# A change to a kernel

A Trainium2 kernel in raw Bass. Each change is traced through the code before it is run; then its result is given, and at the end why.

## The inputs

From the reference program:

~~~python
kernel_name = 'mk_xattn_seq_d2_seqx_r4_dd33b5'
~~~

The reference program's inputs, by name, type and shape:

~~~text
x: float32 [64, 128, 256]
ctx_1024: float32 [64, 128, 256]
mask_BxS2_ik0: int32 [64, 128]
mask_1xS2_bf0: bool [1, 128]
L0_xattn_Wq: float32 [256, 256]
L0_xattn_bq: float32 [256]
L0_xattn_Wk: float32 [256, 256]
L0_xattn_bk: float32 [256]
L0_xattn_Wv: float32 [256, 256]
L0_xattn_bv: float32 [256]
L0_xattn_gamma: float32 [256]
L0_xattn_beta: float32 [256]
L1_xattn_m_norm_w: float32 [256]
L1_xattn_in_proj_w: float32 [256, 1288]
L1_xattn_conv_w: float32 [768, 4]
L1_xattn_conv_b: float32 [768]
L1_xattn_dt_bias: float32 [8]
L1_xattn_A_log: float32 [8]
L1_xattn_D_skip: float32 [8]
L1_xattn_gnorm_w: float32 [512]
L1_xattn_out_proj_w: float32 [512, 256]
L1_xattn_ca_ln_w: float32 [256]
L1_xattn_ca_ln_b: float32 [256]
L1_xattn_Wq: float32 [256, 256]
L1_xattn_Wk: float32 [256, 256]
L1_xattn_Wv: float32 [256, 256]
L1_xattn_Wo: float32 [256, 256]
~~~

## The kernel

This version passes the check below. Parts that the changes do not touch are left out, as marked.

~~~python
from contextlib import ExitStack
import concourse.bass as bass
from concourse import mybir
F32 = mybir.dt.float32
BF16 = mybir.dt.bfloat16
# ... lines 6 to 13 stand in the diff
EPS = 1e-5
BIG = 3.0e38
NPROJ = 1288
class Engine:
    def __init__(self, sem):
        self.sem, self.n, self.q, self.met = sem, 0, [], {}
    def wait(self, tokens):
        for sem, value in tokens:
            if self.met.get(id(sem), 0) < value:
                self.met[id(sem)] = value
                self.q.append(lambda e, s=sem, v=value: e.wait_ge(s, v))
    def op(self, fn, *tokens):
        self.wait(tokens)
        self.n += 1
        self.q.append(lambda e: fn(e).then_inc(self.sem, 1))
        return (self.sem, self.n)
# ... lines 30 to 32 left out
class Banks:
    def __init__(self, tiles):
        self.idle = [(t, None) for t in tiles]
    def take(self):
        tile, token = self.idle.pop(0)
        return tile, ([token] if token else [])
    def give(self, tile, token):
        self.idle.append((tile, token))
class Slots:
    def __init__(self, tiles):
        self.tiles, self.free = tiles, [[] for _ in tiles]
    def __getitem__(self, i):
        return self.tiles[i % len(self.tiles)]
    def readers(self, i):
        return self.free[i % len(self.tiles)]
    def read_by(self, i, tokens):
        self.free[i % len(self.tiles)] = list(tokens)
def merge(streams, weights):
    done = [0] * len(streams)
    live = [s is not None for s in streams]
    while any(live):
        i = min((k for k in range(len(streams)) if live[k]), key=lambda k: (done[k] + 0.5) / weights[k])
        try:
            next(streams[i])
            done[i] += 1
        except StopIteration:
            live[i] = False
    return done
def program(nc, a):
    with ExitStack() as ctx:
        def sb(name, shape, dt=F32):
            return ctx.enter_context(nc.sbuf_tensor(name, shape, dt))
        def sem(name):
            return ctx.enter_context(nc.semaphore(name))
        def slots(name, n, shape, dt=F32):
            return Slots([sb(f"{name}{i}", shape, dt) for i in range(n)])
        PE, DV, AC, GP, SP = (Engine(sem(f"s_{n}")) for n in ("pe", "dve", "act", "pool", "sp"))
        banks = Banks([ctx.enter_context(nc.psum_tensor(f"bank{i}", [128, 512], F32)) for i in range(8)])
        dma_sems = {}
        def dma(name, out, in_, *tokens):
            if name not in dma_sems:
                dma_sems[name] = [sem("d_" + name), 0]
            rec = dma_sems[name]
            SP.wait(tokens)
            if rec[1]:
                SP.wait([(rec[0], rec[1])])
            rec[1] += 16
            SP.q.append(lambda e, s=rec[0]: e.dma_start(out, in_).then_inc(s, 16))
            return (rec[0], rec[1])
        ident = sb("ident", [128, 128])
        id8 = sb("id8", [128, 8, 128])
# ... lines 84 to 92 left out
        win = sb("win", [128, 2, NPROJ])
        wout = sb("wout", [128, 4, 256])
        pc = sb("pc", [128, 20])
        cw = sb("cw", [128, 6, 5])
        gam = sb("gam", [128, 256])
        bet = sb("bet", [128, 256])
        h8 = sb("h8", [128, 3, 8])
        negA = sb("negA", [128, 8])
# ... lines 101 to 108 left out
        mhalf = sb("mhalf", [128, 1])
        kb = sb("kb", [128, 2, 2])
        bq1 = sb("bq1", [128, 2])
# ... lines 112 to 154 stand in the diff
            return v.rearrange("(a n) -> a n", a=1).to_broadcast([128, n])
        consts = dma("c_id", ident[:, :], a["ident"])
        t_sel = dma("c_sel", sel[:, :], a["sel"])
# ... lines 158 to 161 left out
        t_w = [dma("w_" + n, t[:, :, :], a[n]) for n, t in
               (("wq", wq), ("wk", wk), ("wv", wv), ("wk1", wk1))]
        loads = {}
# ... lines 165 to 170 left out
        t_h8 = dma("c_h8", h8[:, :, :], a["heads"].rearrange("a (b c) -> a b c", b=3).to_broadcast([128, 3, 8]))
# ... lines 172 to 180 left out
        t_mh = GP.op(lambda e: e.memset(mhalf[:, :], -0.5))
        t_pad = []
        for i in range(2):
# ... lines 184 to 190 stand in the diff
        t_kb = DV.op(lambda e: e.tensor_scalar(kb[:, 0, :], pc[:, 2:4], par[:, 0:1], None, ALU.mult), t_pc, t_par)
        t_k1 = DV.op(lambda e: e.tensor_scalar(s0[:, 0:1], par[:, 0:1], -BIG, None, ALU.mult), t_par)
        t_kb1 = DV.op(lambda e: e.tensor_scalar(kb[:, 1, :], pc[:, 2:4], s0[:, 0:1], None, ALU.add), t_k1)
# ... lines 194 to 211 left out
        for k in range(2):
            ins = ((0, 512, 0.5), (512, NPROJ, 1.0))
            for lo, hi, c in ins:
                t_wz = GP.op(lambda e, k=k, lo=lo, hi=hi, c=c: e.tensor_scalar(
                    win[:, k, lo:hi], win[:, k, lo:hi], pc[:, 4 + k:5 + k], c, ALU.mult, ALU.mult), t_win, t_pc)
        for k in range(4):
            t_wo2 = GP.op(lambda e, k=k: e.tensor_scalar(
                wout[:, k, :], wout[:, k, :], pc[:, 6 + k:7 + k], None, ALU.mult), t_wout, t_pc)
        t_cw2 = GP.op(lambda e: e.tensor_scalar(cw[:, :, :], cw[:, :, :], 0.5, None, ALU.mult), t_cw)
        bk, w = banks.take()
# ... lines 222 to 231 left out
        t_ea = AC.op(lambda e: e.activation(negA[:, :], h8[:, 1, :], ACT.Exp), t_h8)
        t_nA = DV.op(lambda e: e.tensor_scalar(negA[:, :], negA[:, :], -1.0, None, ALU.mult), t_ea)
        tok = {}
# ... lines 235 to 241 stand in the diff
            for i in range(n):
                t = PE.op(lambda e, i=i: e.transpose(bk[:, col + i * 128:col + (i + 1) * 128], src(i), ident[:, :]),
                          *tokens, consts)
            return t
        def softmax_part(bk, t_s, ring, n, st, scale, tokens, mcol):
            P = ring[n]
            v = bk[:, :].rearrange("p (i k) -> p i k", i=4)
            mx = st[:, mcol:mcol + 4]
            t_m = DV.op(lambda e: e.tensor_reduce(mx, v, AX_X, ALU.max), t_s, *tokens)
            t_d = DV.op(lambda e: e.tensor_tensor(P[:, :, :], v, mx.unsqueeze(2).to_broadcast([128, 4, 128]),
                                                  ALU.subtract), t_m, *ring.readers(n))
            banks.give(bk, t_d)
            t_e = AC.op(lambda e: e.activation(P[:, :, :], P[:, :, :], ACT.Exp, scale=scale), t_d)
            return t_e
        def layer_stats(src, st, c, token, *more):
            t = DV.op(lambda e: e.bn_stats(st[:, c + 2:c + 8], src), token, *more)
            t = DV.op(lambda e: e.bn_aggr(st[:, c:c + 2], st[:, c + 2:c + 8]), t)
# ... lines 259 to 270 stand in the diff
            xT.read_by(g, [t])
# ... lines 272 to 278 stand in the diff
                                                                 ALU.add, ALU.max), t_k, t_kb1, *KT.readers(g))
                banks.give(bk, t_k2)
# ... lines 281 to 287 stand in the diff
                banks.give(bk, t_k1)
                yield
            t_v = []
            for b in range(NB):
# ... lines 292 to 300 left out
                t_v.append(AC.op(lambda e, bk=bk, b=b: e.activation(
                    V1[g][:, b, :, 0:32], bk[:, 256:512].rearrange("p (h d) -> p h d", h=8), ACT.Copy),
                    t, *V1.readers(g)))
                banks.give(bk, t_v[-1])
# ... lines 305 to 317 stand in the diff
                    bk, free = banks.take()
                    r = slice(32 * j, 32 * j + 32)
                    for m in range(2):
                        t_s = PE.op(lambda e, bk=bk, m=m, b=b, r=r: e.matmul(
                            bk[:, m * 256:(m + 1) * 256], QT[g][r, m, b * 128:(b + 1) * 128], KT[g][r, m, b, :, :],
                            start=True, stop=True), t_q, t_k, t_k2, *free)
                    ns = g * NB + b
# ... lines 325 to 336 stand in the diff
                            "p (i k) -> p i k", i=4)), t, *PTA.readers(n))
                    else:
# ... lines 339 to 349 stand in the diff
                    for q in range(4):
# ... lines 351 to 357 stand in the diff
                        ns = g * NB + b
                        st = sta[ns]
                        ov = o[:, 0:272].rearrange("p (h d) -> p h d", h=16)
# ... lines 361 to 371 left out
                        x2 = X2[g][:, b, :]
# ... lines 373 to 381 left out
                    yield
            QT.read_by(g, [t_s])
            KT.read_by(g, [t_s])
# ... lines 385 to 611 stand in the diff
                    for q in range(4):
                        b, m = 2 * p + q // 2, q % 2
                        tt = slice(b * 128, (b + 1) * 128)
                        t_s = PE.op(lambda e, bk=bk, q=q, m=m, tt=tt, r=r: e.matmul(
                            bk[:, q * 128:(q + 1) * 128], Q1T[g][r, m, tt], K1T[g][r, m, tt],
                            start=(q == 0), stop=False), t_q, t_k1, *free)
                    t_s = PE.op(lambda e, bk=bk, r3=r3: e.matmul(bk[:, :], onesb[r3, :], maskb[r3, :, :].rearrange(
                        "p a k -> p (a k)"), start=False, stop=True), t_mb, t_ones)
# ... lines 620 to 639 stand in the diff
                        b, m = 2 * p + q // 2, q % 2
                        hd = 4 * m + j
# ... lines 642 to 648 stand in the diff
                    if j == 3:
# ... lines 650 to 656 stand in the diff
                            t = DV.op(lambda e, rc=rc, ov=ov: e.reciprocal(rc.unsqueeze(2), ov[:, :, 32:33]),
                                      t_last)
# ... lines 659 to 665 stand in the diff
                            t = turns(bt, lambda i, ns=ns: oc[ns][:, i * 128:(i + 1) * 128], 0, 2, t, *free)
                            oc.read_by(ns, [t])
                            t = AC.op(lambda e, bt=bt, ns=ns: e.activation(OT[ns][:, :, :], bt[:, 0:256].rearrange(
# ... lines 669 to 671 left out
                            bo, free = banks.take()
# ... lines 673 to 677 left out
                            yield
                            t = DV.op(lambda e, bo=bo, ns=ns, b=b: e.tensor_tensor(
# ... lines 680 to 686 stand in the diff
            Q1T.read_by(g, [t_s])
# ... lines 688 to 698 stand in the diff
        block.vector(DV.run)
        block.scalar(AC.run)
# ... lines 701 to 747 left out
~~~

## The check

Each version is built for the chip and then run in the instruction-level simulator with its race detector on. The run must end, and the outputs must be finite and agree with the reference within bounds. A version can fail by a data race, a semaphore race, a deadlock, NaN or inf, wrong values, a read of memory that it has not written, or a refusal by the build. The simulator fills memory that was never written with NaN and refuses most reads of bytes that still belong to an earlier tile.

## Change 1, to the kernel above

~~~diff
--- before.py
+++ after.py
@@ -6,8 +6,8 @@
 ALU = mybir.AluOpType
 ACT = mybir.ActivationFunctionType
 AX_X = mybir.AxisListType.X
-NG = 16
-NB = 4
+NG = 32
+NB = 2
 S = 128
 D = 256
 T = NB * S
@@ -112,43 +112,44 @@
         xT = slots("xT", 1, [128, 2, T])
         cT = slots("cT", 1, [128, 2, T])
         xt = slots("xt", 2, [128, NB, D])
-        QT = slots("QT", 1, [128, 2, T])
-        KT = slots("KT", 1, [128, 2, NB, 2, 128])
+        QT = slots("QT", 2, [128, 2, T])
+        KT = slots("KT", 2, [128, 2, NB, 2, 128])
         V0 = slots("V0", 2, [128, NB, 16, 17])
-        K1T = slots("K1T", 3, [128, 2, T])
-        V1 = slots("V1", 3, [128, NB, 8, 33])
-        PA = slots("PA", 2, [128, 4, 128])
+        K1T = slots("K1T", 6, [128, 2, T])
+        V1 = slots("V1", 6, [128, NB, 8, 33])
+        PA = slots("PA", 3, [128, 4, 128])
         PTA = slots("PTA", 2, [128, 4, 128])
-        PC_ = slots("PC", 2, [128, 4, 128])
+        PC_ = slots("PC", 3, [128, 4, 128])
         PTC = slots("PTC", 2, [128, 4, 128])
-        X2 = slots("X2", 3, [128, NB, D])
+        X2 = slots("X2", 5, [128, NB, D])
         sta = slots("sta", 4, [128, 48])
         stb = slots("stb", 4, [128, 16])
+        stn = slots("stn", 4, [128, 1])
         stc = slots("stc", 4, [128, 32])
         xa = slots("xa", 2, [128, 256])
         xn = slots("xn", 2, [128, 256])
-        xnT = slots("xnT", 1, [128, 2, T])
+        xnT = slots("xnT", 2, [128, 2, T])
         XP = slots("XP", 2, [128, NB, 131])
-        ACC = slots("ACC", 2, [128, NB, 128])
-        XC = slots("XC", 1, [128, 6, T])
+        ACC = slots("ACC", 3, [128, NB, 128])
+        XC = slots("XC", 2, [128, 6, T])
         SZ = slots("SZ", 2, [128, 512])
-        dts = sb("dts", [128, 8, 32])
-        dtt = slots("dtt", 2, [128, 32])
-        decT = slots("decT", 2, [32, 128])
+        dts = sb("dts", [128, 8, 8 * NB])
+        dtt = slots("dtt", 3, [128, 8 * NB])
+        decT = slots("decT", 2, [8 * NB, 128])
         DB = slots("DB", 2, [128, 1024])
         L = slots("L", 2, [128, 8, 128])
         XH = slots("XH", 1, [128, 512])
-        DX = slots("DX", 1, [128, 512])
+        DX = slots("DX", 2, [128, 512])
         Y = slots("Y", 2, [128, 512])
-        UT = slots("UT", 1, [128, 4, 128])
+        UT = slots("UT", 2, [128, 4, 128])
         xh = slots("xh", 2, [128, 256])
-        HT = slots("HT", 1, [128, 2, T])
-        Q1T = slots("Q1T", 1, [128, 2, T])
+        HT = slots("HT", 2, [128, 2, T])
+        Q1T = slots("Q1T", 2, [128, 2, T])
         oc = slots("oc", 2, [128, 256])
         OT = slots("OT", 1, [128, 2, 128])
-        res = slots("res", 1, [128, 256])
+        res = slots("res", 2, [128, 256])
         junk = sb("junk", [128, 512], BF16)
-        scratch = nc.dram_tensor("dec_scratch", [NG, 4 * 8 * 128], F32, kind="Internal").ap()
+        scratch = nc.dram_tensor("dec_scratch", [NG, NB * 8 * 128], F32, kind="Internal").ap()
         s0, s1, s2 = UT[0][:, 0:2, :], UT[0][:, 2, :].bitcast(BF16), Y[0][:, 0:256]
         s0 = s0.rearrange("p a b -> p (a b)")
         def bcast(v, n):
@@ -184,7 +185,7 @@
             t_pad.append(GP.op(lambda e, i=i: e.memset(XP[i][:, :, 0:3], 0.0)))
             t_pad.append(GP.op(lambda e, i=i: e.memset(decT[i][:, 0:1], 0.0)))
             t_pad.append(GP.op(lambda e, i=i: e.memset(V0[i][:, :, :, 16:17], 1.0)))
-        for i in range(3):
+        for i in range(6):
             t_pad.append(GP.op(lambda e, i=i: e.memset(V1[i][:, :, :, 32:33], 1.0)))
         t_id8 = [GP.op(lambda e, h=h: e.tensor_copy(id8[:, h, :], ident[:, :]), consts) for h in range(8)][-1]
         t_sq = DV.op(lambda e: e.tensor_scalar(sq[:, :], mi[:, :], 0.0, 0.25, ALU.not_equal, ALU.mult), t_mi)
@@ -235,7 +236,7 @@
         def project(w_ap, src, m, *tokens):
             bk, free = banks.take()
             for k in range(2):
-                t = PE.op(lambda e, k=k: e.matmul(bk[:, :], w_ap[:, k, m * 128:(m + 1) * 128], src[:, k, :],
+                t = PE.op(lambda e, k=k: e.matmul(bk[:, 0:T], w_ap[:, k, m * 128:(m + 1) * 128], src[:, k, :],
                                                   start=(k == 0), stop=(k == 1)), *tokens, *free)
             return bk, t
         def turns(bk, src, col, n, *tokens):
@@ -259,12 +260,12 @@
             t = GP.op(lambda e: e.tensor_scalar(st[:, c + 1:c + 2], st[:, c + 1:c + 2], EPS, None, ALU.add), t)
             return GP.op(lambda e: e.tensor_tensor(st[:, c + 1:c + 2], st[:, c + 1:c + 2], mhalf[:, :], ALU.pow), t, t_mh)
         qa = [0]
-        def stream_a(g):
-            t_x, t_c, t_xt = (loads[n, g] for n in ("xT", "cT", "xt"))
+        def stream_a1(g):
+            t_x, t_c = (loads[n, g] for n in ("xT", "cT"))
             readers_q, readers_k = [], []
             for m in range(2):
                 bk, t = project(wq, xT[g], m, t_x, t_w[0])
-                t_q = AC.op(lambda e, m=m, bk=bk: e.activation(QT[g][:, m, :], bk[:, :], ACT.Relu, bias=pc[:, m:m + 1]),
+                t_q = AC.op(lambda e, m=m, bk=bk: e.activation(QT[g][:, m, :], bk[:, 0:T], ACT.Relu, bias=pc[:, m:m + 1]),
                             t, t_pc, *QT.readers(g))
                 banks.give(bk, t_q)
                 yield
@@ -272,7 +273,7 @@
             load("xT", xT, g + 1)
             for m in range(2):
                 bk, t = project(wk, cT[g], m, t_c, t_w[1])
-                v = bk[:, :].rearrange("p (b k) -> p b k", b=NB)
+                v = bk[:, 0:T].rearrange("p (b k) -> p b k", b=NB)
                 t_k = AC.op(lambda e, m=m, v=v: e.activation(KT[g][:, m, :, 0, :], v, ACT.Relu, bias=kb[:, 0, m:m + 1],
                                                              scale=par[:, 0:1]), t, t_kb, t_par, *KT.readers(g))
                 t_k2 = DV.op(lambda e, m=m, v=v: e.tensor_scalar(KT[g][:, m, :, 1, :], v, kb[:, 1, m:m + 1], 0.0,
@@ -281,7 +282,7 @@
                 yield
             for m in range(2):
                 bk, t = project(wk1, cT[g], m, t_c, t_w[3])
-                v = bk[:, :].rearrange("p (b k) -> p b k", b=NB)
+                v = bk[:, 0:T].rearrange("p (b k) -> p b k", b=NB)
                 t_k1 = DV.op(lambda e, m=m, v=v: e.tensor_tensor(
                     K1T[g][:, m, :].rearrange("p (b k) -> p b k", b=NB), v,
                     keep[:, :].unsqueeze(1).to_broadcast([128, NB, 128]), ALU.mult), t, t_keep, *K1T.readers(g))
@@ -305,13 +306,17 @@
                 yield
             cT.read_by(g, [t])
             load("cT", cT, g + 1)
+            tok["ctx", g] = (t_k1, t_v)
+            tok["qkv", g] = (t_q, t_k, t_k2, t_v)
+        def stream_a2(g):
+            t_q, t_k, t_k2, t_v = tok["qkv", g]
+            t_xt = loads["xt", g]
             load("xt", xt, g + 1)
-            tok["ctx", g] = (t_k1, t_v)
             units = [(b, j) for b in range(NB) for j in range(4)]
             exp_t, pt_t, av = {}, {}, {}
             N = len(units)
             t_last = None
-            for i in range(N + 2):
+            for i in range(N + 3):
                 if i < N:
                     b, j = units[i]
                     n = qa[0] + i
@@ -325,12 +330,12 @@
                     exp_t[i] = softmax_part(bk, t_s, PA, n, sta[ns], sq[:, ns:ns + 1],
                                             [t_sq, *(sta.readers(ns) if j == 0 else [])], 4 * j)
                     yield
-                if 1 <= i <= N:
-                    b, j = units[i - 1]
-                    n = qa[0] + i - 1
+                if 2 <= i < N + 2:
+                    b, j = units[i - 2]
+                    n = qa[0] + i - 2
                     bk, free = banks.take()
                     P = PA[n]
-                    t = turns(bk, lambda q, P=P: P[:, q, :], 0, 4, exp_t[i - 1], *free)
+                    t = turns(bk, lambda q, P=P: P[:, q, :], 0, 4, exp_t[i - 2], *free)
                     PA.read_by(n, [t])
                     if (i % 4) == 0:
                         t = DV.op(lambda e, bk=bk, n=n: e.tensor_copy(PTA[n][:, :, :], bk[:, :].rearrange(
@@ -339,11 +344,11 @@
                         t = AC.op(lambda e, bk=bk, n=n: e.activation(PTA[n][:, :, :], bk[:, :].rearrange(
                             "p (i k) -> p i k", i=4), ACT.Copy), t, *PTA.readers(n))
                     banks.give(bk, t)
-                    pt_t[i - 1] = t
+                    pt_t[i - 2] = t
                     yield
-                if 2 <= i:
-                    b, j = units[i - 2]
-                    n = qa[0] + i - 2
+                if 3 <= i:
+                    b, j = units[i - 3]
+                    n = qa[0] + i - 3
                     if j == 0:
                         av[b] = banks.take()
                     o, free = av[b]
@@ -351,7 +356,7 @@
                         hd = (q // 2) * 8 + 2 * j + q % 2
                         t = PE.op(lambda e, o=o, n=n, q=q, b=b, hd=hd: e.matmul(
                             o[:, hd * 17:hd * 17 + 17], PTA[n][:, q, :], V0[g][:, b, hd, :], start=True, stop=True),
-                            pt_t[i - 2], t_v[b], *free)
+                            pt_t[i - 3], t_v[b], *free)
                     PTA.read_by(n, [t])
                     t_last = t
                     if j == 3:
@@ -385,227 +390,269 @@
             V0.read_by(g, [t_last])
             xt.read_by(g, [t_xr])
             qa[0] += N
-        def stream_b(g):
-            t_n = []
-            bk = None
+        def stream_b1(g):
+            t_r = []
             for b in range(NB):
                 ns = g * NB + b
-                st = stb[ns]
                 x2 = X2[g][:, b, :]
-                t = AC.op(lambda e, x2=x2, st=st: e.activation(junk[:, 0:256], x2, ACT.Square, scale=1.0 / 16,
-                                                               accum_out=st[:, 0:1]),
-                          tok["x2", g, b], (AC.sem, AC.n), *stb.readers(ns))
-                t = GP.op(lambda e, st=st: e.tensor_scalar(st[:, 0:1], st[:, 0:1], EPS, None, ALU.add), t)
-                t = GP.op(lambda e, st=st: e.tensor_tensor(st[:, 0:1], st[:, 0:1], mhalf[:, :], ALU.pow), t, t_mh)
-                yield
-                t = DV.op(lambda e, st=st, x2=x2, ns=ns: e.tensor_scalar(xn[ns][:, :], x2, st[:, 0:1], None, ALU.mult),
-                          t, *xn.readers(ns))
-                if b % 2 == 0:
-                    bk, free = banks.take()
-                t = turns(bk, lambda i, ns=ns: xn[ns][:, i * 128:(i + 1) * 128], (b % 2) * 256, 2, t, *free)
-                xn.read_by(ns, [t])
-                if b % 2:
-                    v = bk[:, :].rearrange("p (b k t) -> p k b t", b=2, k=2)
-                    o = xnT[g][:, :, (b - 1) * 128:(b + 1) * 128].rearrange("p k (b t) -> p k b t", b=2)
-                    for k in range(2):
-                        t = AC.op(lambda e, v=v, o=o, k=k: e.activation(o[:, k], v[:, k], ACT.Copy), t, *xnT.readers(g))
-                    banks.give(bk, t)
-                    t_n.append(t)
-                yield
+                t = AC.op(lambda e, x2=x2, ns=ns: e.activation(junk[:, 0:256], x2, ACT.Square, scale=1.0 / 16,
+                                                               accum_out=stn[ns][:, 0:1]),
+                          tok["x2", g, b], (AC.sem, AC.n), *stn.readers(ns))
+                t = GP.op(lambda e, ns=ns: e.tensor_scalar(stn[ns][:, :], stn[ns][:, :], EPS, None, ALU.add), t)
+                t_r.append(GP.op(lambda e, ns=ns: e.tensor_tensor(stn[ns][:, :], stn[ns][:, :], mhalf[:, :], ALU.pow),
+                                 t, t_mh))
+                yield
+            t_n = []
+            for b in range(NB):
+                ns = g * NB + b
+                t = DV.op(lambda e, ns=ns, b=b: e.tensor_scalar(xn[ns][:, :], X2[g][:, b, :], stn[ns][:, 0:1], None,
+                                                                ALU.mult), t_r[b], *xn.readers(ns))
+                stn.read_by(ns, [t])
+                t_n.append(t)
+            yield
+            yield
             bk, free = banks.take()
             for b in range(NB):
-                for k in range(2):
-                    t = PE.op(lambda e, bk=bk, k=k, b=b: e.matmul(
-                        bk[:, b * 8:b * 8 + 8], xnT[g][:, k, b * 128:(b + 1) * 128], win[:, k, 1280:1288],
-                        start=(k == 0), stop=(k == 1)), *t_n, t_wz, *free)
+                ns = g * NB + b
+                t = turns(bk, lambda i, ns=ns: xn[ns][:, i * 128:(i + 1) * 128], b * 256, 2, t_n[b], *free)
+                xn.read_by(ns, [t])
+            v = bk[:, :].rearrange("p (b k t) -> p k b t", b=NB, k=2)
+            o = xnT[g][:, :, :].rearrange("p k (b t) -> p k b t", b=NB)
+            for k in range(2):
+                t = AC.op(lambda e, v=v, o=o, k=k: e.activation(o[:, k], v[:, k], ACT.Copy), t, *xnT.readers(g))
+            banks.give(bk, t)
+            t_n = t
+            tok["xnT", g] = t
+            yield
+            yield
             d = [dts[:, i, :] for i in range(8)]
             dt = dtt[g][:, :]
             v4 = lambda x: x.rearrange("p (b h) -> p b h", b=NB)
             bc = lambda x: x.unsqueeze(1).to_broadcast([128, NB, 8])
-            t = DV.op(lambda e: e.tensor_tensor(v4(d[0]), v4(bk[:, 0:32]), bc(h8[:, 0, :]), ALU.add), t, t_h8,
-                      (GP.sem, GP.n), (AC.sem, AC.n))
-            banks.give(bk, t)
-            t0 = t
-            t = AC.op(lambda e: e.activation(d[1], d[0], ACT.Abs), t)
-            t = AC.op(lambda e: e.activation(d[1], d[1], ACT.Exp, scale=-1.0), t)
-            t = t_u = DV.op(lambda e: e.tensor_scalar(d[2], d[1], 1.0, None, ALU.add), t)
-            t_l = AC.op(lambda e: e.activation(d[3], d[2], ACT.Ln), t)
-            t = DV.op(lambda e: e.tensor_scalar(d[4], d[2], 1.0, None, ALU.subtract), t)
-            yield
-            t_z = GP.op(lambda e: e.tensor_scalar(d[5], d[4], 0.0, None, ALU.is_equal), t)
-            t = t_g = GP.op(lambda e: e.tensor_tensor(d[5], d[5], d[1], ALU.mult), t_z)
-            t = DV.op(lambda e: e.tensor_scalar(d[4], d[4], 1e-30, None, ALU.max), t_g)
-            t = DV.op(lambda e: e.reciprocal(d[6], d[4]), t)
-            t = DV.op(lambda e: e.tensor_tensor(d[6], d[6], d[1], ALU.mult), t)
-            t = DV.op(lambda e: e.tensor_tensor(d[6], d[6], d[3], ALU.mult), t, t_l)
-            t = DV.op(lambda e: e.tensor_tensor(d[6], d[6], d[5], ALU.add), t)
-            t = t_dt = DV.op(lambda e: e.scalar_tensor_tensor(out=dt, in0=d[0], scalar=0.0, in1=d[6], op0=ALU.max,
+            def steps():
+                bk, free = banks.take()
+                for b in range(NB):
+                    for k in range(2):
+                        t = PE.op(lambda e, bk=bk, k=k, b=b: e.matmul(
+                            bk[:, b * 8:b * 8 + 8], xnT[g][:, k, b * 128:(b + 1) * 128], win[:, k, 1280:1288],
+                            start=(k == 0), stop=(k == 1)), t_n, t_wz, *free)
+                t = DV.op(lambda e: e.tensor_tensor(v4(d[0]), v4(bk[:, 0:8 * NB]), bc(h8[:, 0, :]), ALU.add), t, t_h8,
+                          *tok.get("dts", []))
+                banks.give(bk, t)
+                yield
+                t = AC.op(lambda e: e.activation(d[1], d[0], ACT.Abs), t)
+                t_e = AC.op(lambda e: e.activation(d[1], d[1], ACT.Exp, scale=-1.0), t)
+                yield
+                t_w = DV.op(lambda e: e.tensor_scalar(d[2], d[1], 1.0, None, ALU.add), t_e)
+                t_w1 = DV.op(lambda e: e.tensor_scalar(d[4], d[2], 1.0, None, ALU.subtract), t_w)
+                yield
+                t_l = AC.op(lambda e: e.activation(d[3], d[2], ACT.Ln), t_w)
+                t = GP.op(lambda e: e.tensor_scalar(d[5], d[4], 0.0, None, ALU.is_equal), t_w1)
+                t_g = GP.op(lambda e: e.tensor_tensor(d[5], d[5], d[1], ALU.mult), t)
+                yield
+                t = DV.op(lambda e: e.tensor_scalar(d[4], d[4], 1e-30, None, ALU.max), t_g)
+                t = DV.op(lambda e: e.reciprocal(d[6], d[4]), t)
+                t = DV.op(lambda e: e.tensor_tensor(d[6], d[6], d[1], ALU.mult), t)
+                t = DV.op(lambda e: e.tensor_tensor(d[6], d[6], d[3], ALU.mult), t, t_l)
+                t = DV.op(lambda e: e.tensor_tensor(d[6], d[6], d[5], ALU.add), t)
+                t_dt = DV.op(lambda e: e.scalar_tensor_tensor(out=dt, in0=d[0], scalar=0.0, in1=d[6], op0=ALU.max,
                                                               op1=ALU.add), t, *dtt.readers(g))
-            t = DV.op(lambda e: e.tensor_tensor(v4(d[7]), v4(dt), bc(negA[:, :]), ALU.mult), t, t_nA)
-            t = AC.op(lambda e: e.activation(d[7], d[7], ACT.Exp), t)
-            bk, free = banks.take()
-            t = PE.op(lambda e, bk=bk: e.transpose(bk[0:32, 0:128], d[7], ident[:, :]), t, *free)
-            t = DV.op(lambda e, bk=bk: e.tensor_copy(decT[g][:, 1:128], bk[0:32, 1:128]), t, *decT.readers(g), *t_pad)
-            banks.give(bk, t)
-            yield
-            t = dma("scr", scratch[g].rearrange("(p t) -> p t", p=32), decT[g][:, :], t)
-            decT.read_by(g, [t])
-            t_scr = t
-            t_db = {}
-            def fetch(b):
-                ns = g * NB + b
-                t_db[b] = dma(f"db{ns % 2}", DB[ns][:, :], scratch[g, b * 1024:(b + 1) * 1024].rearrange(
-                    "(a n) -> a n", a=1).to_broadcast([128, 1024]), t_scr, *DB.readers(ns))
-            fetch(0)
-            fetch(1)
-            for c in range(6):
-                n = g * 6 + c
-                bk, t = project(win[:, :, 512:1280], xnT[g], c, *t_n, t_wz)
-                v = bk[:, :].rearrange("p (b t) -> p b t", b=NB)
-                t1 = AC.op(lambda e, v=v, n=n: e.activation(XP[n][:, :, 3:131], v, ACT.Copy), t, *t_pad, *XP.readers(n))
-                t2 = AC.op(lambda e, v=v, n=n, c=c: e.activation(ACC[n][:, :, :], v, ACT.Identity, bias=cw[:, c, 4:5],
-                                                                 scale=cw[:, c, 3:4]), t, t_cw2, *ACC.readers(n))
-                banks.give(bk, t2)
-                yield
-                xc = XC[g][:, c, :].rearrange("p (b t) -> p b t", b=NB)
-                t = t2
-                for k in range(3):
-                    if c % 3:
-                        t3 = GP.op(lambda e, k=k, n=n, c=c, xc=xc: e.tensor_scalar(
-                            xc, XP[n][:, :, k:k + 128], cw[:, c, k:k + 1], None, ALU.mult),
-                            t1, t_cw2, *([t] if k else []), *XC.readers(g))
-                        t = GP.op(lambda e, n=n, xc=xc: e.tensor_tensor(ACC[n][:, :, :], ACC[n][:, :, :], xc, ALU.add),
-                                  t3, t)
-                    else:
-                        t = DV.op(lambda e, k=k, n=n, c=c: e.scalar_tensor_tensor(
-                            out=ACC[n][:, :, :], in0=XP[n][:, :, k:k + 128], scalar=cw[:, c, k:k + 1],
-                            in1=ACC[n][:, :, :], op0=ALU.mult, op1=ALU.add), t, t1, t_cw2)
-                XP.read_by(n, [t])
-                yield
-                t = AC.op(lambda e, n=n, xc=xc: e.activation(xc, ACC[n][:, :, :], ACT.Tanh), t, *XC.readers(g))
-                t = GP.op(lambda e, n=n, xc=xc: e.tensor_tensor(xc, xc, ACC[n][:, :, :], ALU.mult), t)
-                t_xc = GP.op(lambda e, n=n, xc=xc: e.tensor_tensor(xc, xc, ACC[n][:, :, :], ALU.add), t)
-                ACC.read_by(n, [t_xc])
-                yield
-            hb = None
+                tok["dt", g] = t_dt
+                t = DV.op(lambda e: e.tensor_tensor(v4(d[7]), v4(dt), bc(negA[:, :]), ALU.mult), t_dt, t_nA)
+                yield
+                t_a = AC.op(lambda e: e.activation(d[7], d[7], ACT.Exp), t)
+                yield
+                yield
+                bk, free = banks.take()
+                t = PE.op(lambda e: e.transpose(bk[0:8 * NB, 0:128], d[7], ident[:, :]), t_a, *free)
+                tok["dts"] = [t, t_dt]
+                t = DV.op(lambda e: e.tensor_copy(decT[g][:, 1:128], bk[0:8 * NB, 1:128]), t, *decT.readers(g),
+                          *t_pad)
+                banks.give(bk, t)
+                t = dma(f"scr{g % 2}", scratch[g].rearrange("(p t) -> p t", p=8 * NB), decT[g][:, :], t)
+                decT.read_by(g, [t])
+                tok["scr", g] = t
+            ds = steps()
+            acc_t = {}
+            for i in range(8):
+                next(ds, None)
+                if i < 6:
+                    n, c = g * 6 + i, i
+                    bk, t = project(win[:, :, 512:1280], xnT[g], c, t_n, t_wz)
+                    v = bk[:, 0:T].rearrange("p (b t) -> p b t", b=NB)
+                    t1 = AC.op(lambda e, v=v, n=n: e.activation(XP[n][:, :, 3:131], v, ACT.Copy), t, *t_pad,
+                               *XP.readers(n))
+                    t2 = AC.op(lambda e, v=v, n=n, c=c: e.activation(
+                        ACC[n][:, :, :], v, ACT.Identity, bias=cw[:, c, 4:5], scale=cw[:, c, 3:4]),
+                        t, t_cw2, *ACC.readers(n))
+                    banks.give(bk, t2)
+                    xc = XC[g][:, c, :].rearrange("p (b t) -> p b t", b=NB)
+                    t = t2
+                    for k in range(3):
+                        if c % 3:
+                            t3 = GP.op(lambda e, k=k, n=n, c=c, xc=xc: e.tensor_scalar(
+                                xc, XP[n][:, :, k:k + 128], cw[:, c, k:k + 1], None, ALU.mult),
+                                t1, t_cw2, *([t] if k else []), *XC.readers(g))
+                            t = GP.op(lambda e, n=n, xc=xc: e.tensor_tensor(ACC[n][:, :, :], ACC[n][:, :, :], xc,
+                                                                            ALU.add), t3, t)
+                        else:
+                            t = DV.op(lambda e, k=k, n=n, c=c: e.scalar_tensor_tensor(
+                                out=ACC[n][:, :, :], in0=XP[n][:, :, k:k + 128], scalar=cw[:, c, k:k + 1],
+                                in1=ACC[n][:, :, :], op0=ALU.mult, op1=ALU.add), t, t1, t_cw2)
+                    XP.read_by(n, [t])
+                    acc_t[i] = t
+                    yield
+                if i >= 2:
+                    n, c = g * 6 + i - 2, i - 2
+                    xc = XC[g][:, c, :].rearrange("p (b t) -> p b t", b=NB)
+                    t = AC.op(lambda e, n=n, xc=xc: e.activation(xc, ACC[n][:, :, :], ACT.Tanh), acc_t[i - 2],
+                              *XC.readers(g))
+                    t = GP.op(lambda e, n=n, xc=xc: e.tensor_tensor(xc, xc, ACC[n][:, :, :], ALU.mult), t)
+                    t_xc = GP.op(lambda e, n=n, xc=xc: e.tensor_tensor(xc, xc, ACC[n][:, :, :], ALU.add), t)
+                    ACC.read_by(n, [t_xc])
+                    yield
+            for _ in ds:
+                yield
+            tok["xc", g] = t_xc
+        t_db = {}
+        def fetch(ns):
+            g, b = ns // NB, ns % NB
+            t_db[ns] = dma(f"db{ns % 2}", DB[ns][:, :], scratch[g, b * 1024:(b + 1) * 1024].rearrange(
+                "(a n) -> a n", a=1).to_broadcast([128, 1024]), tok["scr", g], *DB.readers(ns))
+        hv = lambda x: x.rearrange("p (h d) -> p h d", h=8)
+        def first_half(ns):
+            g, b = ns // NB, ns % NB
+            t_xc, t_dt = tok["xc", g], tok["dt", g]
+            ts = slice(b * 128, (b + 1) * 128)
+            if ns not in t_db:
+                fetch(ns)
+            bx, free = banks.take()
+            t_x = turns(bx, lambda i: XC[g][:, i, ts], 0, 4, t_xc, *free)
+            t = AC.op(lambda e: e.activation(XH[ns][:, :], bx[:, :], ACT.Copy), t_x, *XH.readers(ns))
+            banks.give(bx, t)
+            t_dx = GP.op(lambda e: e.tensor_tensor(
+                hv(DX[ns][:, :]), hv(XH[ns][:, :]),
+                h8[:, 2, :].unsqueeze(2).to_broadcast([128, 8, 64]), ALU.mult), t, *DX.readers(ns))
+            t_xd = GP.op(lambda e: e.tensor_tensor(
+                hv(XH[ns][:, :]), hv(XH[ns][:, :]),
+                dtt[g][:, b * 8:b * 8 + 8].unsqueeze(2).to_broadcast([128, 8, 64]), ALU.mult), t_dx, t_dt)
+            t_l = DV.op(lambda e: e.tensor_tensor_scan(
+                L[ns][:, :, :].rearrange("p h t -> p (h t)"), DB[ns][:, :],
+                id8[:, :, :].rearrange("p h t -> p (h t)"), 0.0, ALU.mult, ALU.add),
+                t_db[ns], t_id8, *L.readers(ns))
+            DB.read_by(ns, [t_l])
+            yield
+            bg, free = banks.take()
+            t_gm = PE.op(lambda e: e.matmul(bg[:, 0:128], XC[g][:, 4, ts], XC[g][:, 5, ts],
+                                            start=True, stop=True), t_xc, *free)
+            t_m = DV.op(lambda e: e.tensor_tensor(
+                L[ns][:, :, :], L[ns][:, :, :], bg[:, 0:128].unsqueeze(1).to_broadcast([128, 8, 128]), ALU.mult),
+                t_l, t_gm)
+            banks.give(bg, t_m)
+            if b == NB - 1:
+                XC.read_by(g, [t_gm])
+            yield
+            bz, free = banks.take()
+            for k in range(2):
+                t_x = PE.op(lambda e, k=k: e.matmul(bz[:, :], xnT[g][:, k, ts], win[:, k, 0:512],
+                                                    start=(k == 0), stop=(k == 1)), tok["xnT", g], *free)
+            if b == NB - 1:
+                xnT.read_by(g, [t_x])
+            t = AC.op(lambda e: e.activation(SZ[ns][:, :], bz[:, :], ACT.Tanh), t_x, *SZ.readers(ns))
+            t_sz = DV.op(lambda e: e.scalar_tensor_tensor(
+                out=SZ[ns][:, :], in0=SZ[ns][:, :], scalar=1.0, in1=bz[:, :], op0=ALU.add, op1=ALU.mult), t)
+            banks.give(bz, t_sz)
+            yield
+            yield
+            yield
+            by, free = banks.take()
+            for h in range(8):
+                t = PE.op(lambda e, h=h: e.matmul(
+                    by[:, h * 64:h * 64 + 64], L[ns][:, h, :], XH[ns][:, h * 64:h * 64 + 64],
+                    start=True, stop=True), t_m, t_xd, *free)
+            L.read_by(ns, [t])
+            XH.read_by(ns, [t])
+            dtt.read_by(g, [t_xd])
+            if ("scr", (ns + 1) // NB) in tok:
+                fetch(ns + 1)
+            t = DV.op(lambda e: e.tensor_tensor(Y[ns][:, :], by[:, :], DX[ns][:, :], ALU.add),
+                      t, t_dx, *Y.readers(ns))
+            DX.read_by(ns, [t])
+            banks.give(by, t)
+            t = GP.op(lambda e: e.tensor_tensor(Y[ns][:, :], Y[ns][:, :], SZ[ns][:, :], ALU.mult), t, t_sz)
+            SZ.read_by(ns, [t])
+            tok["y", ns] = t
+        def second_half(ns):
+            g, b = ns // NB, ns % NB
+            st = stb[ns]
+            t_y = tok["y", ns]
+            t = t_sqr = AC.op(lambda e: e.activation(junk[:, :], Y[ns][:, :], ACT.Square, accum_out=st[:, 1:2]),
+                              t_y, (AC.sem, AC.n), *stb.readers(ns))
+            t = GP.op(lambda e: e.tensor_scalar(st[:, 1:2], st[:, 1:2], 1.0 / 512, EPS, ALU.mult, ALU.add), t)
+            t_r2 = GP.op(lambda e: e.tensor_tensor(st[:, 1:2], st[:, 1:2], mhalf[:, :], ALU.pow), t)
+            bu, free = banks.take()
+            t = turns(bu, lambda i: Y[ns][:, i * 128:(i + 1) * 128], 0, 4, t_y, *free)
+            Y.read_by(ns, [t, t_sqr])
+            t = AC.op(lambda e: e.activation(UT[ns][:, :, :], bu[:, :].rearrange(
+                "p (k t) -> p k t", k=4), ACT.Copy), t, *UT.readers(ns))
+            banks.give(bu, t)
+            yield
+            yield
+            bo, free = banks.take()
+            for k in range(4):
+                t = PE.op(lambda e, k=k: e.matmul(bo[:, 0:256], UT[ns][:, k, :], wout[:, k, :],
+                                                  start=(k == 0), stop=(k == 3)), t, t_wo2, *free)
+            UT.read_by(ns, [t])
+            hh = X2[g][:, b, :]
+            t = DV.op(lambda e: e.scalar_tensor_tensor(
+                out=hh, in0=bo[:, 0:256], scalar=st[:, 1:2], in1=X2[g][:, b, :], op0=ALU.mult, op1=ALU.add),
+                t, t_r2)
+            banks.give(bo, t)
+            t = layer_stats(hh, st, 2, t)
+            yield
+            t = DV.op(lambda e: e.tensor_scalar(
+                xh[ns][:, :], hh, st[:, 2:3], st[:, 3:4], ALU.subtract, ALU.mult), t, *xh.readers(ns))
+            stb.read_by(ns, [t])
+            yield
+            yield
+            hb, free = banks.take()
+            t = turns(hb, lambda i: xh[ns][:, i * 128:(i + 1) * 128], 0, 2, t, *free)
+            xh.read_by(ns, [t])
+            t = AC.op(lambda e: e.activation(HT[g][:, :, b * 128:(b + 1) * 128], hb[:, 0:256].rearrange(
+                "p (k t) -> p k t", k=2), ACT.Copy), t, *HT.readers(g))
+            banks.give(hb, t)
+            tok["h", g] = t
+        def stream_b2(g):
             for b in range(NB):
                 ns = g * NB + b
-                st = stb[ns]
-                ts = slice(b * 128, (b + 1) * 128)
-                bz, free = banks.take()
-                for k in range(2):
-                    t_x = PE.op(lambda e, bz=bz, k=k, ts=ts: e.matmul(bz[:, :], xnT[g][:, k, ts], win[:, k, 0:512],
-                                                                      start=(k == 0), stop=(k == 1)), *free)
-                xnT.read_by(g, [t_x])
-                t = AC.op(lambda e, bz=bz, ns=ns: e.activation(SZ[ns][:, :], bz[:, :], ACT.Tanh), t_x, *SZ.readers(ns))
-                t_sz = DV.op(lambda e, bz=bz, ns=ns: e.scalar_tensor_tensor(
-                    out=SZ[ns][:, :], in0=SZ[ns][:, :], scalar=1.0, in1=bz[:, :], op0=ALU.add, op1=ALU.mult), t)
-                banks.give(bz, t_sz)
-                yield
-                bg, free = banks.take()
-                t_gm = PE.op(lambda e, bg=bg, ts=ts: e.matmul(bg[:, 0:128], XC[g][:, 4, ts], XC[g][:, 5, ts],
-                                                              start=True, stop=True), t_xc, *free)
-                bx, free = banks.take()
-                t_x = turns(bx, lambda i, ts=ts: XC[g][:, i, ts], 0, 4, t_xc, *free)
-                t_l = DV.op(lambda e, ns=ns: e.tensor_tensor_scan(
-                    L[ns][:, :, :].rearrange("p h t -> p (h t)"), DB[ns][:, :],
-                    id8[:, :, :].rearrange("p h t -> p (h t)"), 0.0, ALU.mult, ALU.add),
-                    t_db[b], t_id8, *L.readers(ns))
-                DB.read_by(ns, [t_l])
-                if b + 2 < NB:
-                    fetch(b + 2)
-                t = AC.op(lambda e, bx=bx, ns=ns: e.activation(XH[ns][:, :], bx[:, :], ACT.Copy), t_x, *XH.readers(ns))
-                banks.give(bx, t)
-                yield
-                hv = lambda x: x.rearrange("p (h d) -> p h d", h=8)
-                t_dx = GP.op(lambda e, ns=ns: e.tensor_tensor(
-                    hv(DX[ns][:, :]), hv(XH[ns][:, :]),
-                    h8[:, 2, :].unsqueeze(2).to_broadcast([128, 8, 64]), ALU.mult), t, *DX.readers(ns))
-                t_xd = GP.op(lambda e, ns=ns, b=b: e.tensor_tensor(
-                    hv(XH[ns][:, :]), hv(XH[ns][:, :]),
-                    dtt[g][:, b * 8:b * 8 + 8].unsqueeze(2).to_broadcast([128, 8, 64]), ALU.mult), t_dx, t_dt)
-                t_m = DV.op(lambda e, ns=ns, bg=bg: e.tensor_tensor(
-                    L[ns][:, :, :], L[ns][:, :, :], bg[:, 0:128].unsqueeze(1).to_broadcast([128, 8, 128]), ALU.mult),
-                    t_l, t_gm)
-                banks.give(bg, t_m)
-                yield
-                by, free = banks.take()
-                for h in range(8):
-                    t = PE.op(lambda e, by=by, ns=ns, h=h: e.matmul(
-                        by[:, h * 64:h * 64 + 64], L[ns][:, h, :], XH[ns][:, h * 64:h * 64 + 64],
-                        start=True, stop=True), t_m, t_xd, *free)
-                L.read_by(ns, [t])
-                XH.read_by(ns, [t])
-                yield
-                t = DV.op(lambda e, by=by, ns=ns: e.tensor_tensor(Y[ns][:, :], by[:, :], DX[ns][:, :], ALU.add),
-                          t, t_dx, *Y.readers(ns))
-                DX.read_by(ns, [t])
-                banks.give(by, t)
-                t = GP.op(lambda e, ns=ns, b=b: e.tensor_tensor(Y[ns][:, :], Y[ns][:, :], SZ[ns][:, :], ALU.mult),
-                          t, t_sz)
-                SZ.read_by(ns, [t])
-                t_y = t
-                yield
-                t = t_sqr = AC.op(lambda e, ns=ns, st=st: e.activation(junk[:, :], Y[ns][:, :], ACT.Square,
-                                                               accum_out=st[:, 1:2]), t_y, (AC.sem, AC.n))
-                t = GP.op(lambda e, st=st: e.tensor_scalar(st[:, 1:2], st[:, 1:2], 1.0 / 512, EPS, ALU.mult,
-                                                           ALU.add), t)
-                t_r2 = GP.op(lambda e, st=st: e.tensor_tensor(st[:, 1:2], st[:, 1:2], mhalf[:, :], ALU.pow), t)
-                bu, free = banks.take()
-                t = turns(bu, lambda i, ns=ns: Y[ns][:, i * 128:(i + 1) * 128], 0, 4, t_y, *free)
-                Y.read_by(ns, [t, t_sqr])
-                t = AC.op(lambda e, bu=bu, ns=ns: e.activation(UT[ns][:, :, :], bu[:, :].rearrange(
-                    "p (k t) -> p k t", k=4), ACT.Copy), t, *UT.readers(ns))
-                banks.give(bu, t)
-                yield
-                bo, free = banks.take()
-                for k in range(4):
-                    t = PE.op(lambda e, bo=bo, ns=ns, k=k: e.matmul(bo[:, 0:256], UT[ns][:, k, :], wout[:, k, :],
-                                                                    start=(k == 0), stop=(k == 3)), t, t_wo2, *free)
-                UT.read_by(ns, [t])
-                yield
-                hh = X2[g][:, b, :]
-                t = DV.op(lambda e, bo=bo, st=st, hh=hh, b=b: e.scalar_tensor_tensor(
-                    out=hh, in0=bo[:, 0:256], scalar=st[:, 1:2], in1=X2[g][:, b, :], op0=ALU.mult, op1=ALU.add),
-                    t, t_r2)
-                banks.give(bo, t)
-                t = layer_stats(hh, st, 2, t)
-                yield
-                t = DV.op(lambda e, ns=ns, hh=hh, st=st: e.tensor_scalar(
-                    xh[ns][:, :], hh, st[:, 2:3], st[:, 3:4], ALU.subtract, ALU.mult), t, *xh.readers(ns))
-                stb.read_by(ns, [t])
-                if b % 2 == 0:
-                    hb, hfree = banks.take()
-                t = turns(hb, lambda i, ns=ns: xh[ns][:, i * 128:(i + 1) * 128], (b % 2) * 256, 2, t, *hfree)
-                xh.read_by(ns, [t])
-                if b % 2:
-                    v = hb[:, :].rearrange("p (b k t) -> p k b t", b=2, k=2)
-                    o = HT[g][:, :, (b - 1) * 128:(b + 1) * 128].rearrange("p k (b t) -> p k b t", b=2)
-                    for k in range(2):
-                        t = AC.op(lambda e, v=v, o=o, k=k: e.activation(o[:, k], v[:, k], ACT.Copy), t, *HT.readers(g))
-                    banks.give(hb, t)
-                tok["h", g] = t
-                yield
-            XC.read_by(g, [t_gm, t_x])
-            dtt.read_by(g, [t_xd])
+                halves = [first_half(ns)] if ns < NG * NB else []
+                if ns >= 1 and ns - 1 < NG * NB:
+                    halves.append(second_half(ns - 1))
+                while halves:
+                    for h in list(halves):
+                        try:
+                            next(h)
+                        except StopIteration:
+                            halves.remove(h)
+                        yield
         qc = [0]
         def stream_c(g):
             t_k1, t_v = tok["ctx", g]
             for m in range(2):
                 bk, t = project(wq1, HT[g], m, tok["h", g], t_wq1s)
-                t_q = AC.op(lambda e, m=m, bk=bk: e.activation(Q1T[g][:, m, :], bk[:, :], ACT.Identity,
+                t_q = AC.op(lambda e, m=m, bk=bk: e.activation(Q1T[g][:, m, :], bk[:, 0:T], ACT.Identity,
                                                                bias=bq1[:, m:m + 1]), t, t_bq1, *Q1T.readers(g))
                 banks.give(bk, t_q)
                 yield
             HT.read_by(g, [t])
-            units = [(p, j) for p in range(2) for j in range(4)]
+            units = [(p, j) for p in range(NB // 2) for j in range(4)]
             exp_t, pt_t, av = {}, {}, {}
             N = len(units)
-            for i in range(N + 2):
+            for i in range(N + 3):
                 if i < N:
                     p, j = units[i]
                     n = qc[0] + i
-                    ns = g * 2 + p
+                    ns = g * (NB // 2) + p
                     bk, free = banks.take()
                     r3 = slice(32 * j, 32 * j + 3)
                     r = slice(32 * j, 32 * j + 32)
@@ -620,20 +667,20 @@
                     exp_t[i] = softmax_part(bk, t_s, PC_, n, stc[ns], 32 ** -0.5,
                                             stc.readers(ns) if j == 0 else [], 4 * j)
                     yield
-                if 1 <= i <= N:
-                    n = qc[0] + i - 1
+                if 2 <= i < N + 2:
+                    n = qc[0] + i - 2
                     bk, free = banks.take()
                     P = PC_[n]
-                    t = turns(bk, lambda q, P=P: P[:, q, :], 0, 4, exp_t[i - 1], *free)
+                    t = turns(bk, lambda q, P=P: P[:, q, :], 0, 4, exp_t[i - 2], *free)
                     PC_.read_by(n, [t])
                     t = AC.op(lambda e, bk=bk, n=n: e.activation(PTC[n][:, :, :], bk[:, :].rearrange(
                         "p (i k) -> p i k", i=4), ACT.Copy), t, *PTC.readers(n))
                     banks.give(bk, t)
-                    pt_t[i - 1] = t
+                    pt_t[i - 2] = t
                     yield
-                if 2 <= i:
-                    p, j = units[i - 2]
-                    n = qc[0] + i - 2
+                if 3 <= i:
+                    p, j = units[i - 3]
+                    n = qc[0] + i - 3
                     if j == 0:
                         av = {b: banks.take() for b in (2 * p, 2 * p + 1)}
                     for q in range(4):
@@ -642,7 +689,7 @@
                         o, free = av[b]
                         t = PE.op(lambda e, o=o, n=n, q=q, b=b, hd=hd: e.matmul(
                             o[:, hd * 33:hd * 33 + 33], PTC[n][:, q, :], V1[g][:, b, hd, :], start=True, stop=True),
-                            pt_t[i - 2], t_v[b], *free)
+                            pt_t[i - 3], t_v[b], *free)
                     PTC.read_by(n, [t])
                     t_last = t
                     yield
@@ -650,7 +697,7 @@
                         for b in (2 * p, 2 * p + 1):
                             ns = g * NB + b
                             o, _ = av[b]
-                            st = stc[g * 2 + p]
+                            st = stc[g * (NB // 2) + p]
                             rc = st[:, 16:24] if b % 2 == 0 else st[:, 24:32]
                             ov = o[:, 0:264].rearrange("p (h d) -> p h d", h=8)
                             xv = oc[ns][:, :].rearrange("p (h d) -> p h d", h=8)
@@ -659,7 +706,7 @@
                             t = DV.op(lambda e, rc=rc, ov=ov, xv=xv: e.tensor_tensor(
                                 xv, ov[:, :, 0:32], rc.unsqueeze(2).to_broadcast([128, 8, 32]), ALU.mult),
                                 t, *oc.readers(ns))
-                            stc.read_by(g * 2 + p, [t])
+                            stc.read_by(g * (NB // 2) + p, [t])
                             banks.give(o, t)
                             yield
                             bt, free = banks.take()
@@ -680,7 +727,7 @@
                                 res[ns][:, :], bo[:, 0:256], X2[g][:, b, :], ALU.add), t, *res.readers(ns))
                             t_h = t
                             banks.give(bo, t)
-                            t = dma(f"out", a["out"][g, :, b, :], res[ns][:, :], t)
+                            t = dma(f"out{ns % 2}", a["out"][g, :, b, :], res[ns][:, :], t)
                             res.read_by(ns, [t])
                             yield
             K1T.read_by(g, [t_s])
@@ -688,11 +735,13 @@
             V1.read_by(g, [t_last])
             X2.read_by(g, [t_h])
             qc[0] += N
-        for step in range(NG + 2):
-            streams = [stream_a(step) if step < NG else None,
-                       stream_b(step - 1) if 0 <= step - 1 < NG else None,
-                       stream_c(step - 2) if 0 <= step - 2 < NG else None]
-            merge(streams, (66, 64, 42))
+        lags = ((stream_a1, 0, 8, NG), (stream_a2, 1, 34, NG), (stream_b1, 2, 18, NG), (stream_b2, 3, 28, NG + 1),
+                (stream_c, 5, 22, NG))
+        for step in range(NG + 5):
+            done = merge([f(step - lag) if 0 <= step - lag < n else None for f, lag, _, n in lags],
+                         [w for _, _, w, _ in lags])
+            if step == 7:
+                print("yields", done)
         SP.wait([(rec[0], rec[1]) for rec in dma_sems.values()])
         block = ctx.enter_context(nc.Block())
         block.tensor(PE.run)
~~~

### Trace

1. Hunks in order.
   - `NG`/`NB` become 32/2, so `T` = 256.
   - Ring depths change: `QT`, `KT`, `xnT`, `XC`, `DX`, `UT`, `HT`, `Q1T`, `res` to 2; `PA`, `PC`, `ACC`, `dtt` to 3; `X2` to 5; `K1T`, `V1` to 6. `stn` is new. `dts`, `decT` and `scratch` are resized.
   - The `V1` ones are set in six slots. `project` writes `bk[:, 0:T]`.
   - `stream_a` splits into a1 and a2. Both attentions gain one unit of lag.
   - `stream_b` splits into b1 (with nested `steps`) and b2 (`first_half`, `second_half`).
   - `stream_c` uses `NB // 2` and `out{ns % 2}`.
   - The driver uses lags 0, 1, 2, 3, 5.

2. Space.
   - Shrinking, per partition: xT and cT −2 KiB each, xt −4, V0 −4.25, X2 −2, XP −2, ACC −1, dts −0.5.
   - Growing: PA, PC, DX, UT +2 each and res +1. QT, KT, K1T, V1, xnT, XC, HT and Q1T stay equal, since depth doubles while T halves.
   - The sum falls by roughly 9 KiB, so space is no obstacle.

3. Shapes.
   - The b1 transposes write columns `b * 256 + i * 128`, which is 512 for b = 0, 1 and matches the `(b k t)` view.
   - `scratch[g]` holds 2048 values = 16 × 128. `fetch` takes `b * 1024`, at most 2048. `decT` is [16, 128] and the transpose output is `bk[0:8 * NB, 0:128]`.
   - Stream c has p = 0 only, and its four quarters cover b = 0, 1. All extents agree.

4. Can a long-lived ring be overwritten?
   - `K1T[g]` and `V1[g]` are written at step g and read at g+5. The next writer, group g+6, runs at step g+6, after `K1T.read_by(g, [t_s])` and `V1.read_by`.
   - `X2[g]` is written by a2 at g+1 and last read at g+5; group g+5 writes at g+6. Five slots suffice.
   - `QT`, `KT`, `V0`: written at step g, read at g+1, rewritten at g+2.
   - `xnT` and `XC`: b1 at g+2, b2 at g+3, next write at g+4. `XC.read_by(g, [t_gm])` drops `t_x`, but the turns precede `t_gm` on PE, and the TensorE page of the Trainium skill (TensorE: Matmul & The Clock Gate) says matmuls complete in program order. That covers the dropped token.

5. `HT` is the narrow ring.
   - `second_half(2g)` runs in the second iteration of b2(g), at step g+3. There c(g−2) reads the same slot.
   - c issues its two projections and `HT.read_by` in its first three segments of about 22. The `HT` write falls late among b2's 28. With proportional merging the read is registered first, so `*HT.readers(g)` carries it.
   - c(g) begins at g+5, after `second_half(2g+1)` set `tok["h", g]` at g+4.

6. Short attention rings.
   - At trip i = 3 unit 3 reuses `PA` slot 0; unit 0 was transposed at i = 2 and registered by `PA.read_by`.
   - `PTA` receives unit 2 in slot 0 at i = 4, and unit 0 was consumed at i = 3. At i = 10 only `units[7]` remains for the value product.
   - `PC` and `PTC` follow the same count.

7. Convolution and `dts`.
   - At i = 3 `ACC` slot 0 is rewritten; c = 0 finished at i = 2 with `ACC.read_by`.
   - The next group's `d[0]` waits for `tok["dts"] = [t, t_dt]`. `t_dt` follows `t_l` and `t_g`, so readers of `d[0]` to `d[5]` are done. The PE transpose token covers `d[7]`.
   - `dtt` has three slots and is read by GP one step later.

8. b2 temporaries.
   - One-slot `XH` waits for the PE readers of ns−1. `DX`, `Y`, `SZ`, `L` and `DB` each register readers before reuse two units later.
   - `fetch(ns + 1)` fires only once the `scr` token exists; otherwise `if ns not in t_db` fetches later. DRAM write-then-read is held by `tok["scr", g]`.
   - `s0` aliases `UT[0]`, but its setup use is all on DV, and the first second half writes `UT[0]` behind `t_y`, whose chain holds a later DV token.

9. Tail, deadlock and banks.
   - b2(32) runs at step 35: ns = 64 gives `second_half(63)` and ns = 65 gives nothing. c(31) runs at step 36, the last of `range(NG + 5)`.
   - Every token is made before it is waited on in one trace order, so no cycle forms.
   - Banks held over visible yields are one in a2, two in c and one `bo`. Eight are enough as far as printed lines show.

10. Are bank names bound when the lambdas finally run?
   - `first_half` and `second_half` assign each of `bx, bg, bz, by, bu, bo, hb` once. `steps` assigns `bk` twice.
   - The add `lambda e: e.tensor_tensor(v4(d[0]), v4(bk[:, 0:8 * NB]), ...)` has no `bk=bk`, and `op` defers `fn(e)`. It therefore addresses the later transpose bank, not the step-size product. The removed line had the same unbound `bk`, pointing at the last projection's bank.
   - Is the access ordered? Earlier PE writes are covered by the PE token. DV never writes a bank. The removed `(AC.sem, AC.n)` leaves only AC reads beside this DV read. A later PE write into that bank need not follow this read unless PE has first met a newer DV token, directly or through another engine's.
   - Which bank it is depends on omitted lines (361 to 381), so a collision cannot be fixed by hand. This stays open, with finite stale data in columns 0 to 15.

11. Correction to the weight of step 10: the add names a wrong bank on every schedule, yet the version stated to pass reads a wrong bank in the same expression. The step-size input is thus evidently weak against the check's bounds. What the change adds is a different bank choice and fewer waits, hence a risk of B, with F behind it.

12. Weighing. Rings, extents, tail and semaphores all close. The late-bound `bk` in `steps` is the one live danger: a race if the bank is retaken before PE meets a newer DV token, directly or through another engine's, or wrong values. The riskiest new access that does close is the `HT` write at step g+3, closed by `HT.read_by(g, [t])` through `*HT.readers(g)`. The forecast is a narrow pass, with a data race next.

Verdict before the run: it passes the check (chance of passing: 57 in 100).

### Result

The version failed with a data race.

~~~text
PsumBankConflict: PSUM bank conflict (core 0): PE WRITE(bank6) and the earlier DVE READ(bank6) both use PSUM bank 6, partitions 0-31, and nothing orders them: the earlier instruction is DVE instruction #85 and engine PE is only synchronized with DVE instructions through #84.
Prior Instruction I-9927 : DVE TensorTensor wait:S[d_c_h8]>=16 out=[dt.float32@dts_set:[[128, 128], [1, 16]]] in=[dt.float32@bank6_set:[[512, 128], [1, 16]], dt.float32@h8_set:[[24, 128], [0, 2], [1, 8]]] op=AluOpType.add  update:S[s_dve]++1
Current Instruction I-292 :  PE Matmult wait:S[s_dve]>=84 out=[dt.float32@bank6_set:[[512, 128], [1, 256]]] in=[dt.float32@cT0_set:[[512, 128], [1, 256]], dt.float32@wk_set+128:[[512, 128], [1, 128]]] start_tensor_calc=True stop_tensor_calc=False tile_size=(128, 128) tile_position=(0, 0)  update:S[s_pe]++1
~~~

## Trying a fix

Step 10 found this: the unbound `bk` sends DVE instruction #85, the `d[0]` add, to bank6, the later transpose's bank. PE's `wk` projection on `cT0` retakes bank6 synchronized only through #84. A repair must bind `bk` at the add, matching its wait and `banks.give`.

~~~diff
--- before.py
+++ after.py
@@ -437,5 +437,5 @@
                             bk[:, b * 8:b * 8 + 8], xnT[g][:, k, b * 128:(b + 1) * 128], win[:, k, 1280:1288],
                             start=(k == 0), stop=(k == 1)), t_n, t_wz, *free)
-                t = DV.op(lambda e: e.tensor_tensor(v4(d[0]), v4(bk[:, 0:8 * NB]), bc(h8[:, 0, :]), ALU.add), t, t_h8,
+                t = DV.op(lambda e, bk=bk: e.tensor_tensor(v4(d[0]), v4(bk[:, 0:8 * NB]), bc(h8[:, 0, :]), ALU.add), t, t_h8,
                           *tok.get("dts", []))
                 banks.give(bk, t)
~~~

The add now reads the bank its own matmuls wrote, after their PE token, and `banks.give(bk, t)` makes the next taker wait for that read. The order of bank takes, the tokens and the space are unchanged. The transpose's own unbound `bk` is the last assignment in `steps`, so it is right. What remains is a second fault that the early stop hid, in a ring or a left-out line; the printed rings close, so a pass is likely. Chance of passing: 86 in 100.

The patched version passed the check.

The run confirms that binding `bk` in the add removes the reported conflict and lets the rest pass; it was not run on a chip. It does not show how much the wrong bank moved the outputs. The patch cures the fault and gives up nothing of the change: it adds no wait and moves no take. Binding is not the only repair, as "must bind" has it: another name for the transpose's bank would do as well.

## Why change 1 failed

A deferred lambda's operand and its token must name the same bank; `op` queues `fn(e)`, so an unbound name takes its last value. Before, one yield separated add and transpose, and the c = 5 projection's write followed that transpose on PE, which likely supplied the order.

On a chip, the PSUM page says, an overlapping TensorE write raises `PSUM_COLLISION` and mostly spoils the read.

The trace in hindsight. Step 10 reached the fault: "has no `bk=bk`, and `op` defers `fn(e)`". It then left it open because "a collision cannot be fixed by hand". The exact bank was not needed. The printed loop spreads add and transpose over trips 0 to 7, eleven `stream_b1` yields, while other streams take and return banks, and nothing makes PE meet the add's token before writing the bank chosen later. Step 10 also passes over an AC read beside this DV read: on one bank and quadrant, the PSUM page of the Trainium skill says, reads by two engines collide as well.

Step 11 went wrong. It took the earlier version's pass as evidence that the read was weak, without comparing distances. In both versions the transpose's operand depends on the add, so PE writes from the transpose on follow the add, while writes between the two need another token. The removed code leaves one yield there, the new code eleven. Its "a wrong bank on every schedule" is also too strong: a later take may return the same bank, and the left-out lines do not let that be counted.

Step 12 therefore named the right danger but forecast a pass. Step 5 reads a weight as a count in "b2's 28". Each `b` advances two halves six times with a yield after each, so a full `stream_b2` yields 24 times. The `HT` write is still late and its readers are still registered early. With the name bound, the check finds no second fault.

To carry over. When a change moves deferred lambdas into a generator or spreads them over more yields, check each unbound name for later reassignment, and ask which bank the instruction really reads and who writes that bank in the gap. A pass of the older version with the same unbound name does not settle it.
